# A change to a kernel

A Trainium2 kernel in raw Bass. Each change is traced through the code before it is run; then its result is given, and at the end why.

## The inputs

From the reference program:

~~~python
kernel_name = 'mk_xattn_ffn_d1_seqx_r4_8832a4'
~~~

The reference program's inputs, by name, type and shape:

~~~text
x: float32 [16, 128, 256]
ctx_1024: float32 [16, 128, 256]
L0_xattn_w_q: float32 [256, 256]
L0_xattn_b_q: float32 [256]
L0_xattn_w_k: float32 [256, 256]
L0_xattn_b_k: float32 [256]
L0_xattn_w_v: float32 [256, 256]
L0_xattn_b_v: float32 [256]
L0_xattn_w_o: float32 [256, 256]
L0_xattn_b_o: float32 [256]
L0_ffn_W_fc: float32 [1024, 256]
L0_ffn_W_proj: float32 [256, 1024]
~~~

## The kernel

This version passes the check below. Parts that the changes do not touch are left out, as marked.

~~~python
import concourse.bass as bass
import numpy as np
from concourse import mybir
from contextlib import ExitStack
def layout():
    batches, seq, model, heads, ffn = 16, 128, 256, 16, 1024
    return batches, seq, model, heads, model // heads, ffn
def xattn_ffn_program(nc, x, ctx_t, wq_t, wk_t, wv_t, wo_t, wfc_t, wproj_t, qk_bias, b_v, b_o, out):
    F32, F32R = mybir.dt.float32, mybir.dt.float32r
    BF16, F16, I32 = mybir.dt.bfloat16, mybir.dt.float16, mybir.dt.int32
    ALU = mybir.AluOpType
    ACT = mybir.ActivationFunctionType
    AX = mybir.AxisListType
    B, S, D, H, DH, F = layout()
    P = 128
    GB = 2
    G = B // GB
    GT = GB * S
    C = D // P
    FC = F // P
    FI = FC // 2
    HQ = 4
    NQ = H // HQ
    GQ = GB * NQ
    PARTS = 3
    KINDS = 2
    PART_ROWS = [[0, 0, 0, 1, 1, 2], [0, 1, 2, 0, 1, 0]]
    BLOCKS = len(PART_ROWS[0])
    ROWS = BLOCKS * DH
    ROWS_M = ROWS + PARTS
    QKB = 3
    VB = 3
    PB = 3
    VW = PARTS * DH + 1
    HB = H // 2
    STEPS, BETA, THRESHOLD = 5, 0.9, 1.0
    EPS = 1e-5
    SCALE = DH ** -0.5
    T_S1, T_MSPLIT, T_MT = -8, -4, -3
    T_ST, T_PLO, T_PV, T_OEV, T_OT, T_OP = 0, 1, 2, 6, 7, 9
    T_NORM1, T_CTX, T_XT = -18, -17, -16
    T_QK = [-13, -14]
    T_V, T_XB = -10, -1
    T_DEV2, T_NORM2, T_XT2 = 15, 17, 18
    T_G = [20, 22, 24, 26]
    T_H = [23, 25, 27, 29]
    T_Y, T_LIF, T_SPT = 30, [31, 32, 33, 35, 37], 38
    T_STATS1, T_DEV1, T_ONES, T_WO = -14, -12, [-14, 2, 10], -2
    T_FC, T_PROJ = 4, 8
    QUARTERS = range(T_NORM1, (G - 1) * GQ + T_SPT + 2)
    def at(u, start, step, count):
        i, rest = divmod(u - start, step)
        return i if rest == 0 and 0 <= i < count else None
    def group_at(u, start):
        return at(u, start, GQ, G)
    def batch_at(u, start):
        return at(u, start, NQ, B)
    def quarter_at(u, start):
        return at(u, start, 1, B * NQ)
    ctx = ExitStack()
    with ctx:
        def sb(name, shape, dt):
            return ctx.enter_context(nc.sbuf_tensor(name, shape, dt))
        def pb(name, shape, dt):
            return ctx.enter_context(nc.psum_tensor(name, shape, dt))
        def sem(name):
            return ctx.enter_context(nc.semaphore(name))
        X = sb("X", [P, B, D], F32)
# ... lines 69 to 77 left out
        Q = sb("Q", [P, QKB, H, GT], BF16)
        K = sb("K", [P, QKB, H, GT], BF16)
        V = sb("V", [P, VB, GB, H, VW], BF16)
# ... lines 81 to 83 left out
        m_parts = sb("m_parts", [P, PARTS, H], BF16)
# ... lines 85 to 87 left out
        inv_sum = sb("inv_sum", [P, H], F32)
        att = sb("att", [P, D], F32)
        att_hi = sb("att_hi", [P, C, S], F32R)
        att_lo = sb("att_lo", [P, C, S], F32R)
        x2_hi = sb("x2_hi", [P, C, GT], F32R)
        x2_lo = sb("x2_lo", [P, C, GT], F32R)
        h_f32 = sb("h_f32", [P, 2, GT], F32)
        h_hi = sb("h_hi", [P, 2, 2, GT], F32R)
        h_lo = sb("h_lo", [P, 2, 2, GT], F32R)
        y_in = sb("y_in", [P, C, GT], F32)
        mem = sb("mem", [P, C, GT], F32)
        fired = sb("fired", [P, STEPS, C, GT], BF16)
        w_sizes = [("k", C, D), ("q", C, D), ("v", C, D), ("o", C, D), ("fc", C, F), ("proj", FC, D)]
        q_space = Q[:, QKB - 1, :, :].rearrange("p h t -> p (h t)").bitcast(F32)
        W_raw = {n: q_space[:, C * D * i:C * D * (i + 1)].rearrange("p (c w) -> p c w", c=C)
                 for i, (n, c, w) in enumerate(w_sizes[0:4])}
        W_raw.update({n: sb(f"w_{n}_raw", [P, c, w], F32)[:, :, :] for n, c, w in w_sizes[4:]})
        W_hi = {n: sb(f"w_{n}_hi", [P, c, w], F32R) for n, c, w in w_sizes}
        W_lo = {n: sb(f"w_{n}_lo", [P, c, w], F32R) for n, c, w in w_sizes}
        WS = 512
        W_SLICES = C * F // WS
# ... lines 109 to 112 left out
        ident_bf = sb("ident_bf", [P, P], BF16)
# ... lines 114 to 124 left out
        p_g = pb("p_g", [P, 2, GT], F32)
        p_y = pb("p_y", [P, C, GT], F32)
        p_mm = pb("p_mm", [P, 512], F32)
        p_heads = p_o[:, :, 0:HB * VW].rearrange("p b (h d) -> p b h d", h=HB)
        att_heads = att[:, :].rearrange("p (b h d) -> p b h d", b=2, h=HB)
        inv_heads = inv_sum[:, :].rearrange("p (b h) -> p b h", b=2)
        p_t_bf = p_t[:, :].bitcast(BF16)
        x_in = [sem("x_in_first"), sem("x_in_half"), sem("x_in_rest")]
        ctx_in, w_in = sem("ctx_in"), {n: sem(f"w_in_{n}") for n, _, _ in w_sizes}
        bias_qk_in, bias_v_in, bias_o_in = sem("bias_qk_in"), sem("bias_v_in"), sem("bias_o_in")
        w_hi_done = {n: sem(f"w_hi_{n}") for n, _, _ in w_sizes}
        w_lo_done = {n: sem(f"w_lo_{n}") for n, _, _ in w_sizes}
        ident_step, ident_done = sem("ident_step"), sem("ident_done")
        k_ones_done, v_ones_done = sem("k_ones_done"), sem("v_ones_done")
        norm_step, lif_step, att_step = sem("norm_step"), sem("lif_step"), sem("att_step")
        msplit_step, h_step = sem("msplit_step"), sem("h_step")
        dev1_done, dev2_done = sem("dev1_done"), sem("dev2_done")
        xn_done, xt_done, xt_hi_done, xt_lo_done = (sem(n) for n in ("xn_done", "xt_done", "xt_hi_done", "xt_lo_done"))
        ctx_hi_done, ctx_lo_done = sem("ctx_hi_done"), sem("ctx_lo_done")
        qk_done, qk_a, qk_r, qk_b, qk_c, stacked = (
            [sem(n + k) for k in ("_q", "_k")] for n in ("done", "part_a", "rest", "part_b", "part_c", "stacked"))
        v_done, v_a, v_r, v_r2, v_b, v_c = (sem(n) for n in ("v_done", "v_a", "v_r", "v_r2", "v_b", "v_c"))
        s_done, max_done, msplit_done = sem("s_done"), sem("max_done"), sem("msplit_done")
        mt_done, mcopy_done, mrow_in = sem("mt_done"), sem("mcopy_done"), sem("mrow_in")
        st_done, exp_done, plo_done, plo_pool_done, pv_done = (
            sem(n) for n in ("st_done", "exp_done", "plo_done", "plo_pool_done", "pv_done"))
        inv_done = sem("inv_done")
        o_read, att_done, ot_done, ot_hi, ot_lo = (sem(n) for n in ("o_read", "att_done", "ot_done", "ot_hi", "ot_lo"))
        o_done, xb_done, x1_done, stats2_done = (sem(n) for n in ("o_done", "xb_done", "x1_done", "stats2_done"))
        xn2_done, xt2_done, xt2_hi, xt2_lo = (sem(n) for n in ("xn2_done", "xt2_done", "xt2_hi", "xt2_lo"))
        relu_done = sem("relu_done")
        g_done, h_hi_done, h_lo_done, h_done = (sem(n) for n in ("g_done", "h_hi_done", "h_lo_done", "h_done"))
        y_done, fired_done, spt_done, fin_done = (sem(n) for n in ("y_done", "fired_done", "spt_done", "fin_done"))
        out_done = sem("out_done")
        def w_slice(w, n, s):
            whole = w[n] if w is W_raw else w[n][:, :, :]
            return whole.rearrange("p c w -> p (c w)")[:, WS * s:WS * (s + 1)]
        block = ctx.enter_context(nc.Block())
        @block.sync
        def _(sp):
            def load_w(n, w):
                sp.dma_start(W_raw[n], w.rearrange("(c p) w -> p c w", p=P)).then_inc(w_in[n], 16)
            def load_x(b0, b1, done):
                sp.dma_start(X[:, b0:b1, :], x[b0:b1, :, :].rearrange("b s d -> s b d")).then_inc(done, 16)
            def load_ctx(g):
                if g:
                    sp.wait_ge(ctx_hi_done, g)
                    sp.wait_ge(ctx_lo_done, g)
                sp.dma_start(ctx_raw[:, :, :], ctx_t[:, GT * g:GT * (g + 1)].rearrange("(c p) t -> p c t", p=P))\
                    .then_inc(ctx_in, 16)
            load_x(0, GB, x_in[0])
            load_ctx(0)
            load_w("k", wk_t)
            load_w("q", wq_t)
            sp.dma_start(bias_qk[:, :], qk_bias).then_inc(bias_qk_in, 16)
            load_x(GB, B // 2, x_in[1])
            load_w("v", wv_t)
            sp.dma_start(bias_v[:, :], b_v.partition_broadcast(P)).then_inc(bias_v_in, 16)
            sp.dma_start(bias_o[:, :], b_o.partition_broadcast(P)).then_inc(bias_o_in, 16)
            load_x(B // 2, B, x_in[2])
            load_w("o", wo_t)
            load_w("fc", wfc_t)
            load_w("proj", wproj_t)
            for u in QUARTERS:
                for kind in range(KINDS):
                    g = group_at(u, T_QK[kind] + 2)
                    if g is not None:
                        if g == QKB - 1:
                            for n, _, _ in w_sizes[0:4]:
                                sp.wait_ge(w_hi_done[n], 1)
                                sp.wait_ge(w_lo_done[n], 1)
                        if g >= QKB:
                            sp.wait_ge(st_done, GQ * (g - QKB + 1))
                        for part, ready in enumerate((qk_a[kind], qk_b[kind], qk_c[kind])):
                            sp.wait_ge(ready, C * (g + 1) if part == 0 else g + 1)
                            for r, p in enumerate(PART_ROWS[kind]):
                                if p == part:
                                    dst = (Q, K)[kind][DH * r:DH * (r + 1), g % QKB, :, :]
                                    sp.dma_start(dst.rearrange("d (h m) t -> d h (m t)", m=C),
                                                 parts[:, kind, part, :, :].rearrange("p m t -> p (m t)"))\
                                        .then_inc(stacked[kind], 16)
                g = group_at(u, T_CTX + 2)
                if g is not None and g + 1 < G:
                    load_ctx(g + 1)
                g = group_at(u, T_SPT + 1)
                if g is not None:
                    sp.wait_ge(fin_done, g + 1)
                    sp.dma_start(out[GB * g:GB * (g + 1), :, :].rearrange("b s d -> s b d"),
                                 X[:, GB * g:GB * (g + 1), :]).then_inc(out_done, 16)
            sp.wait_ge(out_done, 16 * G)
        @block.gpsimd
        def _(pool):
            msplit_steps = [0]
            def msplit_tick(ins):
                msplit_steps[0] += 1
                ins.then_inc(msplit_step, 1)
                pool.wait_ge(msplit_step, msplit_steps[0])
            def split_lo(n, s):
                pool.wait_ge(w_hi_done[n], s + 1)
                nc.gpsimd.tensor_tensor(w_slice(W_lo, n, s), w_slice(W_raw, n, s),
                                        w_slice(W_hi, n, s).bitcast(F32), ALU.subtract).then_inc(w_lo_done[n], 1)
            def ones_of_k(b, ones_before):
                pool.wait_ge(*ones_before)
                rows = K[ROWS:ROWS_M, b, :, :].rearrange("p h t -> p (h t)").bitcast(F32)
                two_ones = float(np.array([0x3f803f80], np.uint32).view(np.float32)[0])
                nc.gpsimd.memset(rows, two_ones).then_inc(k_ones_done, 1)
                pool.wait_ge(k_ones_done, b + 1)
            nc.gpsimd.memset(ident[:, :], 0.0).then_inc(ident_step, 1)
            pool.wait_ge(ident_step, 1)
            nc.gpsimd.affine_select(out=ident[:, :], in_=ident[:, :], compare_op=ALU.not_equal, fill=1.0,
                                    base=0, pattern=[[-1, P]], channel_multiplier=1).then_inc(ident_done, 1)
            nc.gpsimd.memset(V[:, :, :, :, DH:DH + 1], 1.0).then_inc(v_ones_done, 1)
            for u in QUARTERS:
                n = batch_at(u, T_MSPLIT)
                if n is not None:
                    pool.wait_ge(max_done, NQ * (n + 1))
                    if n:
                        pool.wait_ge(mt_done, n)
                    m = row_max[:, n % 3, :]
                    msplit_tick(nc.gpsimd.tensor_scalar(m_rest[:, :], m, -1.0, None, ALU.mult))
                    msplit_tick(nc.gpsimd.tensor_scalar(m_parts[:, 0, :], m_rest[:, :], 1.0, None, ALU.mult))
                    msplit_tick(nc.gpsimd.tensor_tensor(m_rest[:, :], m_rest[:, :], m_parts[:, 0, :], ALU.subtract))
                    msplit_tick(nc.gpsimd.tensor_scalar(m_parts[:, 1, :], m_rest[:, :], 1.0, None, ALU.mult))
                    nc.gpsimd.tensor_tensor(m_parts[:, 2, :], m_rest[:, :], m_parts[:, 1, :],
                                            ALU.subtract).then_inc(msplit_done, 1)
                i = quarter_at(u, T_PLO)
                if i is not None and i % 2:
                    pool.wait_ge(exp_done, i + 1)
                    nc.gpsimd.tensor_tensor(prob_lo[:, i % PB, :], prob[:, i % PB, :], prob_hi[:, i % PB, :],
                                            ALU.subtract).then_inc(plo_pool_done, 1)
                g = group_at(u, T_CTX + 1)
                if g is not None:
                    pool.wait_ge(ctx_hi_done, g + 1)
                    if g:
                        pool.wait_ge(v_done, g)
                    nc.gpsimd.tensor_tensor(ctx_lo[:, :, :], ctx_raw[:, :, :], ctx_hi[:, :, :].bitcast(F32),
                                            ALU.subtract).then_inc(ctx_lo_done, 1)
                    if g == 0:
                        split_lo("k", 0)
                for kind in range(KINDS):
                    g = group_at(u, T_QK[kind] + 2)
                    if g is not None:
                        pool.wait_ge(qk_b[kind], g + 1)
                        nc.gpsimd.tensor_tensor(parts[:, kind, 2, :, :], qk_rest[:, kind, :, :],
                                                parts[:, kind, 1, :, :], ALU.subtract).then_inc(qk_c[kind], 1)
                g = group_at(u, T_V + 2)
                if g is not None:
                    pool.wait_ge(v_a, g + 1)
                    rest = v_rest[:, :, :].rearrange("p k (h d) -> p k h d", h=H)
                    nc.gpsimd.tensor_tensor(rest, rest, V[:, g % VB, :, :, 0:DH], ALU.subtract).then_inc(v_r2, 1)
                g = group_at(u, T_V + 4)
                if g is not None:
                    pool.wait_ge(v_b, g + 1)
                    rest = v_rest[:, :, :].rearrange("p k (h d) -> p k h d", h=H)
                    nc.gpsimd.tensor_tensor(V[:, g % VB, :, :, 2 * DH + 1:VW], rest,
                                            V[:, g % VB, :, :, DH + 1:2 * DH + 1], ALU.subtract).then_inc(v_c, 1)
                g = group_at(u, T_XB)
                if g is not None:
                    if g == 0:
                        pool.wait_ge(bias_o_in, 16)
                    pool.wait_ge(xn_done, GB * (g + 1))
                    xs = X[:, GB * g:GB * (g + 1), :]
                    nc.gpsimd.tensor_tensor(xs, xs, bias_o[:, :].unsqueeze(1).to_broadcast([P, GB, D]),
                                            ALU.add).then_inc(xb_done, 1)
                for j in range(FI):
                    g = group_at(u, T_G[j] + 1)
                    if g is not None:
                        i = FI * g + j
                        pool.wait_ge(h_hi_done, i + 1)
                        nc.gpsimd.tensor_tensor(h_lo[:, i % 2, :, :], h_f32[:, :, :], h_hi[:, i % 2, :, :].bitcast(F32),
                                                ALU.subtract).then_inc(h_lo_done, 1)
                if u == T_ONES[0]:
                    ones_of_k(0, (w_lo_done["k"], 1))
                if u == T_QK[0] + 1:
                    split_lo("v", 0)
                if u == T_WO:
                    split_lo("o", 0)
# ... lines 302 to 310 left out
        def _(act):
            h_steps = [0]
            def h_tick(ins):
                h_steps[0] += 1
                ins.then_inc(h_step, 1)
                act.wait_ge(h_step, h_steps[0])
            def copy(dst, src):
                return nc.scalar.activation(dst, src, ACT.Copy)
            def split_hi(n, s):
                act.wait_ge(w_in[n], 16)
                copy(w_slice(W_hi, n, s), w_slice(W_raw, n, s)).then_inc(w_hi_done[n], 1)
            def normalise(dst, k, b, done):
                nc.scalar.activation(dst, X[:, b, :], ACT.Identity, bias=shift[:, k, b:b + 1],
                                     scale=rstd[:, k, b:b + 1]).then_inc(done, 1)
            act.wait_ge(ctx_in, 16)
            copy(ctx_hi[:, :, :], ctx_raw[:, :, :]).then_inc(ctx_hi_done, 1)
            split_hi("k", 0)
            split_hi("q", 0)
            for u in QUARTERS:
                i = quarter_at(u, T_ST)
                if i is not None:
                    act.wait_ge(st_done, i + 1)
                    if i >= PB:
                        act.wait_ge(pv_done, i - PB + 1)
                    nc.scalar.activation(prob[:, i % PB, :], p_st[:, :], ACT.Exp, scale=SCALE).then_inc(exp_done, 1)
                for j in range(FI):
                    g = group_at(u, T_G[j] + 1)
                    if g is not None:
                        i = FI * g + j
                        act.wait_ge(relu_done, i + 1)
                        h_tick(nc.scalar.activation(h_f32[:, :, :], h_f32[:, :, :], ACT.Square))
                        if i >= 2:
                            act.wait_ge(h_done, i - 1)
                        copy(h_hi[:, i % 2, :, :], h_f32[:, :, :]).then_inc(h_hi_done, 1)
                g = group_at(u, T_Y)
                if g is not None:
                    act.wait_ge(h_done, FI * (g + 1))
                    if g:
                        act.wait_ge(fired_done, g)
                    copy(y_in[:, :, :], p_y[:, :, :]).then_inc(y_done, 1)
                for kind in range(KINDS):
                    g = group_at(u, T_QK[kind] + 1)
                    if g is not None:
                        act.wait_ge(qk_r[kind], C * (g + 1))
                        copy(parts[:, kind, 1, :, :], qk_rest[:, kind, :, :]).then_inc(qk_b[kind], 1)
                rest = v_rest[:, :, :].rearrange("p k (h d) -> p k h d", h=H)
                g = group_at(u, T_V + 1)
                if g is not None:
                    act.wait_ge(v_r, g + 1)
                    if g >= VB:
                        act.wait_ge(pv_done, GQ * (g - VB + 1))
                    copy(V[:, g % VB, :, :, 0:DH], rest).then_inc(v_a, 1)
                g = group_at(u, T_V + 3)
                if g is not None:
                    act.wait_ge(v_r2, g + 1)
                    copy(V[:, g % VB, :, :, DH + 1:2 * DH + 1], rest).then_inc(v_b, 1)
                g = group_at(u, T_CTX)
                if g:
                    act.wait_ge(ctx_in, 16 * (g + 1))
                    act.wait_ge(v_done, g)
                    copy(ctx_hi[:, :, :], ctx_raw[:, :, :]).then_inc(ctx_hi_done, 1)
                for j in range(FI):
                    g = group_at(u, T_G[j])
                    if g is not None:
                        i = FI * g + j
                        act.wait_ge(g_done, i + 1)
                        if i:
                            act.wait_ge(h_lo_done, i)
                        nc.scalar.activation(h_f32[:, :, :], p_g[:, :, :], ACT.Relu).then_inc(relu_done, 1)
                n = batch_at(u, T_OT)
                if n is not None:
                    act.wait_ge(ot_done, n + 1)
                    if n:
                        act.wait_ge(o_done, n)
                    copy(att_hi[:, :, :], p_t[:, 0:D].rearrange("p (c s) -> p c s", c=C)).then_inc(ot_hi, 1)
                for kind in range(KINDS):
                    g = group_at(u, T_QK[kind])
# ... lines 388 to 397 left out
                if g is not None:
                    act.wait_ge(xt_done, g + 1)
                    if g:
                        act.wait_ge(qk_done[0], g)
                    copy(xt_hi[:, :, :], p_t[:, :].rearrange("p (c t) -> p c t", c=C)).then_inc(xt_hi_done, 1)
                g = group_at(u, T_XT2)
                if g is not None:
                    act.wait_ge(xt2_done, g + 1)
                    if g:
                        act.wait_ge(g_done, FI * g)
                    copy(x2_hi[:, :, :], p_t[:, :].rearrange("p (c t) -> p c t", c=C)).then_inc(xt2_hi, 1)
                n = batch_at(u, T_MT)
                if n is not None:
                    act.wait_ge(mt_done, n + 1)
                    if n >= 2:
                        act.wait_ge(mrow_in, 16 * (n - 1))
                    copy(m_rows[:, n % 2, :], p_t_bf[0:PARTS * H, 0:S]).then_inc(mcopy_done, 1)
                    act.wait_ge(mcopy_done, n + 1)
                    g, k = divmod(n, GB)
# ... lines 417 to 419 left out
                if g is not None:
                    act.wait_ge(dev1_done, 2 if g else 1)
                    if g:
                        act.wait_ge(xt_done, g)
# ... lines 424 to 436 left out
                if T_FC <= u < T_FC + W_SLICES:
                    split_hi("fc", u - T_FC)
                if T_PROJ <= u < T_PROJ + W_SLICES:
                    split_hi("proj", u - T_PROJ)
        @block.vector
        def _(dve):
            norm_steps, lif_steps = [0], [0]
            def norm_tick(ins):
                norm_steps[0] += 1
                ins.then_inc(norm_step, 1)
            def norm_settle():
                dve.wait_ge(norm_step, norm_steps[0])
            def lif_tick(ins):
                lif_steps[0] += 1
                ins.then_inc(lif_step, 1)
            def lif_settle():
                dve.wait_ge(lif_step, lif_steps[0])
            def deviation(k, b0, b1, s, done):
                v, y, t, bits = (a[:, k, b0:b1] for a in (var_eps, rstd, newton, guess))
                norm_settle()
                if s == 0:
                    ins = nc.vector.tensor_scalar(v, mean_var[:, k, b0:b1, 1], EPS, None, ALU.add)
                elif s == 1:
                    ins = nc.vector.tensor_scalar(bits, v.bitcast(I32), 1, None, ALU.logical_shift_right)
                elif s == 2:
                    ins = nc.vector.tensor_scalar(bits, bits, -1, 0x5f3759df, ALU.mult, ALU.add)
                elif s < DEV_STEPS - 1:
                    i, part = divmod(s - 3, 3)
                    a = y if i else bits.bitcast(F32)
                    if part == 0:
                        ins = nc.vector.tensor_tensor(t, a, a, ALU.mult)
                    elif part == 1:
                        ins = nc.vector.scalar_tensor_tensor(out=t, in0=t, scalar=-0.5, in1=v,
                                                             op0=ALU.mult, op1=ALU.mult)
                    else:
                        ins = nc.vector.scalar_tensor_tensor(out=y, in0=t, scalar=1.5, in1=a,
                                                             op0=ALU.add, op1=ALU.mult)
                else:
                    nc.vector.scalar_tensor_tensor(out=shift[:, k, b0:b1], in0=mean_var[:, k, b0:b1, 0], scalar=-1.0,
                                                   in1=y, op0=ALU.mult, op1=ALU.mult).then_inc(done, 1)
                    return
                norm_tick(ins)
            DEV_STEPS = 13
            def statistics(b0, b1):
                for b in range(b0, b1):
                    norm_tick(nc.vector.bn_stats(stats[:, 0, b, :], X[:, b, :]))
            def aggregate(b0, b1):
                norm_settle()
                for b in range(b0, b1):
                    norm_tick(nc.vector.bn_aggr(mean_var[:, 0, b, :], stats[:, 0, b, :]))
            def deviation2(u, slot):
                for quarter in range(3):
                    g = group_at(u, T_DEV2 + quarter)
                    if g is not None:
                        s = 5 * quarter + slot
                        if s < GB:
                            b = GB * g + s
                            dve.wait_ge(stats2_done, b + 1)
                            norm_tick(nc.vector.bn_aggr(mean_var[:, 1, b, :], stats[:, 1, b, :]))
                        else:
                            deviation(1, GB * g, GB * (g + 1), s - GB, dev2_done)
            def membrane(u, part):
                y, m = y_in[:, :, :], mem[:, :, :]
                for t in range(STEPS):
                    g = group_at(u, T_LIF[t])
                    if g is None:
                        continue
                    if t == 0:
                        if part == 2:
                            dve.wait_ge(y_done, g + 1)
                            if g:
                                dve.wait_ge(spt_done, g)
                            lif_tick(nc.vector.tensor_scalar(fired[:, t, :, :], y, THRESHOLD, None, ALU.is_gt))
                        continue
                    lif_settle()
                    if part == 0:
                        lif_tick(nc.vector.scalar_tensor_tensor(out=m, in0=y if t == 1 else m, scalar=BETA, in1=y,
                                                                op0=ALU.mult, op1=ALU.add))
                    elif part == 1:
                        lif_tick(nc.vector.tensor_tensor(m, m, fired[:, t - 1, :, :], ALU.subtract))
                    else:
                        ins = nc.vector.tensor_scalar(fired[:, t, :, :], m, THRESHOLD, None, ALU.is_gt)
                        if t < STEPS - 1:
                            lif_tick(ins)
                        else:
                            ins.then_inc(fired_done, 1)
            dve.wait_ge(x_in[0], 16)
            statistics(0, GB)
            aggregate(0, GB)
            for s in range(DEV_STEPS):
                deviation(0, 0, GB, s, dev1_done)
            dve.wait_ge(ident_done, 1)
            nc.vector.tensor_copy(ident_bf[:, :], ident[:, :]).then_inc(ident_done, 1)
            dve.wait_ge(w_hi_done["q"], 1)
            nc.vector.tensor_tensor(w_slice(W_lo, "q", 0), w_slice(W_raw, "q", 0),
                                    w_slice(W_hi, "q", 0).bitcast(F32), ALU.subtract).then_inc(w_lo_done["q"], 1)
            dve.wait_ge(x_in[1], 16)
            statistics(GB, B // 2)
            for u in QUARTERS:
                n = batch_at(u, T_OEV)
                if n is not None:
                    dve.wait_ge(pv_done, NQ * (n + 1))
                    if n:
                        dve.wait_ge(ot_done, n)
                    nc.vector.tensor_copy(att_heads, p_heads[:, :, :, 0:DH]).then_inc(att_step, 1)
                    nc.vector.reciprocal(inv_heads, p_heads[:, :, :, DH]).then_inc(inv_done, 1)
                n = batch_at(u, T_OEV)
                if n is not None:
                    dve.wait_ge(att_step, 2 * n + 1)
                    nc.vector.tensor_tensor(att_heads, att_heads, p_heads[:, :, :, DH + 1:2 * DH + 1],
                                            ALU.add).then_inc(att_step, 1)
                i = quarter_at(u, T_S1)
                if i is not None:
                    n, q = divmod(i, NQ)
                    if q == 0 and n >= 3:
                        dve.wait_ge(msplit_done, n - 2)
                    dve.wait_ge(s_done, i + 1)
                    nc.vector.tensor_reduce(row_max[:, n % 3, HQ * q:HQ * (q + 1)], p_s[:, :, :],
                                            AX.X, ALU.max).then_inc(max_done, 1)
                deviation2(u, 0)
                n = batch_at(u, T_OEV)
                if n is not None:
                    dve.wait_ge(att_step, 2 * n + 2)
                    nc.vector.tensor_tensor(att_heads, att_heads, p_heads[:, :, :, 2 * DH + 1:VW],
                                            ALU.add).then_inc(o_read, 1)
                g = group_at(u, T_V + 1)
                if g is not None:
                    if g == 0:
                        dve.wait_ge(bias_v_in, 16)
# ... lines 566 to 568 left out
                    nc.vector.tensor_tensor(v_rest[:, :, :], p_mm[:, :].rearrange("p (k d) -> p k d", k=GB),
                                            bias_v[:, :].unsqueeze(1).to_broadcast([P, GB, D]),
                                            ALU.add).then_inc(v_r, 1)
                for kind in range(KINDS):
                    g = group_at(u, T_QK[kind] + 1)
                    if g is not None:
# ... lines 575 to 577 left out
                        for m in range(C):
                            nc.vector.scalar_tensor_tensor(out=qk_rest[:, kind, m, :], in0=p_mm[:, GT * m:GT * (m + 1)],
                                                           scalar=bias_qk[:, C * kind + m:C * kind + m + 1],
                                                           in1=parts[:, kind, 0, m, :],
                                                           op0=ALU.add, op1=ALU.subtract).then_inc(qk_r[kind], 1)
                n = batch_at(u, T_OT + 1)
                if n is not None:
                    dve.wait_ge(ot_hi, n + 1)
                    nc.vector.tensor_tensor(att_lo[:, :, :], p_t[:, 0:D].rearrange("p (c s) -> p c s", c=C),
                                            att_hi[:, :, :].bitcast(F32), ALU.subtract).then_inc(ot_lo, 1)
                membrane(u, 0)
                deviation2(u, 1)
                n = batch_at(u, T_OP + 1)
                if n is not None:
                    dve.wait_ge(o_done, n + 1)
                    dve.wait_ge(xb_done, n // GB + 1)
                    nc.vector.tensor_tensor(X[:, n, :], p_mm[:, 0:D], X[:, n, :], ALU.add).then_inc(x1_done, 1)
                g = group_at(u, T_XT + 1)
                if g is not None:
                    dve.wait_ge(xt_hi_done, g + 1)
                    nc.vector.tensor_tensor(xt_lo[:, :, :], p_t[:, :].rearrange("p (c t) -> p c t", c=C),
                                            xt_hi[:, :, :].bitcast(F32), ALU.subtract).then_inc(xt_lo_done, 1)
                g = group_at(u, T_XT2 + 1)
                if g is not None:
                    dve.wait_ge(xt2_hi, g + 1)
                    nc.vector.tensor_tensor(x2_lo[:, :, :], p_t[:, :].rearrange("p (c t) -> p c t", c=C),
                                            x2_hi[:, :, :].bitcast(F32), ALU.subtract).then_inc(xt2_lo, 1)
                g = group_at(u, T_SPT + 1)
                if g is not None:
# ... lines 607 to 639 left out
        def _(pe):
            t_reader, mm_reader = [], []
            def free(reader):
                if reader:
                    pe.wait_ge(*reader)
            def product(dst, w, x, first, last):
                nc.tensor.matmul(dst, w[0], x[0], start=first, stop=False)
                nc.tensor.matmul(dst, w[0], x[1], start=False, stop=False)
                return nc.tensor.matmul(dst, w[1], x[0], start=False, stop=last)
            def transposed(src):
                for c in range(C):
                    for k in range(GB):
                        cols = slice(GT * c + S * k, GT * c + S * (k + 1))
                        last = nc.tensor.transpose(p_t[:, cols], src[:, k, P * c:P * (c + 1)], ident[:, :])
                return last
            for u in QUARTERS:
# ... lines 656 to 747 left out
                if g is not None:
# ... lines 749 to 751 left out
                    for k in range(GB):
                        toks = slice(S * k, S * (k + 1))
                        for c in range(C):
                            last = product(p_mm[:, D * k:D * (k + 1)], (ctx_hi[:, c, toks], ctx_lo[:, c, toks]),
                                           (W_hi["v"][:, c, :], W_lo["v"][:, c, :]), c == 0, c == C - 1)
                    last.then_inc(v_done, 1)
                    mm_reader = (v_r, g + 1)
                n = batch_at(u, T_OT)
                if n is not None:
                    pe.wait_ge(att_done, n + 1)
                    free(t_reader)
                    for c in range(C):
                        last = nc.tensor.transpose(p_t[:, S * c:S * (c + 1)], att[:, P * c:P * (c + 1)], ident[:, :])
                    last.then_inc(ot_done, 1)
                    t_reader = (ot_lo, n + 1)
                i = quarter_at(u, T_PV)
                if i is not None:
                    n, q = divmod(i, NQ)
                    g, k = divmod(n, GB)
                    if q == 0 and n:
                        pe.wait_ge(o_read, n)
                    if q == 0 and k == 0:
                        pe.wait_ge(v_c, g + 1)
                        if g == 0:
                            pe.wait_ge(v_ones_done, 1)
                    if i % 2 == 0:
                        pe.wait_ge(plo_done, i // 2 + 1)
                    else:
                        pe.wait_ge(plo_pool_done, i // 2 + 1)
                    for j in range(HQ):
                        bank, h = divmod(HQ * q + j, HB)
# ... lines 783 to 785 left out
                        last = nc.tensor.matmul(p_heads[:, bank, h, :], prob_lo[:, i % PB, S * j:S * (j + 1)], v,
                                                start=False, stop=True)
                    last.then_inc(pv_done, 1)
                g = group_at(u, T_XT)
                if g is not None:
                    if g == 0:
                        pe.wait_ge(ident_done, 1)
                    pe.wait_ge(xn_done, GB * (g + 1))
                    free(t_reader)
                    transposed(xn).then_inc(xt_done, 1)
                    t_reader = (xt_lo_done, g + 1)
                g = group_at(u, T_XT2)
                if g is not None:
                    pe.wait_ge(xn2_done, GB * (g + 1))
                    free(t_reader)
                    transposed(xn2).then_inc(xt2_done, 1)
                    t_reader = (xt2_lo, g + 1)
                n = batch_at(u, T_MT)
                if n is not None:
                    if n == 0:
                        pe.wait_ge(ident_done, 2)
                    pe.wait_ge(msplit_done, n + 1)
                    free(t_reader)
                    nc.tensor.transpose(p_t_bf[0:PARTS * H, 0:S], m_parts[:, :, :].rearrange("p a h -> p (a h)"),
                                        ident_bf[:, :]).then_inc(mt_done, 1)
                    t_reader = (mcopy_done, n + 1)
                g = group_at(u, T_SPT)
                if g is not None:
                    pe.wait_ge(fired_done, g + 1)
                    free(t_reader)
                    for k in range(GB):
                        for m in range(C):
                            for t in range(STEPS):
                                last = nc.tensor.matmul(p_t[:, D * k + P * m:D * k + P * (m + 1)],
                                                        fired[:, t, m, S * k:S * (k + 1)], ident_bf[:, :],
                                                        start=t == 0, stop=t == STEPS - 1)
                    last.then_inc(spt_done, 1)
                    t_reader = (fin_done, g + 1)
def kernel(**inputs):
    import concourse.bacc as bacc
    from concourse.bass_utils import run_bass_kernel_spmd
    B, S, D, H, DH, F = layout()
    C = D // 128
    a = {n: np.asarray(v) for n, v in inputs.items()}
    def by_dim(w):
        return w.reshape(H // C, C, DH, -1).transpose(1, 2, 0, 3).reshape(D, -1)
    b_q = by_dim(a["L0_xattn_b_q"][:, None]).reshape(C, 128)
    b_k = by_dim(a["L0_xattn_b_k"][:, None]).reshape(C, 128)
    arrays = {
        "x": a["x"],
        "ctx_t": a["ctx_1024"].reshape(B * S, D).T,
        "wq_t": by_dim(a["L0_xattn_w_q"]).T,
        "wk_t": by_dim(a["L0_xattn_w_k"]).T,
        "wv_t": a["L0_xattn_w_v"].T,
        "wo_t": a["L0_xattn_w_o"].T,
        "wfc_t": a["L0_ffn_W_fc"].T,
        "wproj_t": a["L0_ffn_W_proj"].T,
        "qk_bias": np.concatenate([b_q, b_k]).T,
        "b_v": a["L0_xattn_b_v"],
        "b_o": a["L0_xattn_b_o"],
    }
    arrays = {n: np.ascontiguousarray(v) for n, v in arrays.items()}
    nc = bacc.Bacc("TRN2", target_bir_lowering=False, num_devices=1)
    args = [nc.dram_tensor(n, v.shape, mybir.dt.from_np(v.dtype), kind="ExternalInput").ap()
            for n, v in arrays.items()]
    out = nc.dram_tensor("out", (B, S, D), mybir.dt.float32, kind="ExternalOutput").ap()
    xattn_ffn_program(nc, *args, out)
    r = run_bass_kernel_spmd(nc, [arrays], core_ids=[0])
    return r.results[0]["out"]
~~~

## The check

Each version is built for the chip and then run in the instruction-level simulator with its race detector on. The run must end, and the outputs must be finite and agree with the reference within bounds. A version can fail by a data race, a semaphore race, a deadlock, NaN or inf, wrong values, a read of memory that it has not written, or a refusal by the build. The simulator fills memory that was never written with NaN and refuses most reads of bytes that still belong to an earlier tile.

## Change 1, to the kernel above

~~~diff
--- before.py
+++ after.py
@@ -44,7 +44,8 @@
     T_DEV2, T_NORM2, T_XT2 = 15, 17, 18
     T_G = [20, 22, 24, 26]
     T_H = [23, 25, 27, 29]
-    T_Y, T_LIF, T_SPT = 30, [31, 32, 33, 35, 37], 38
+    T_Y, T_LIF, T_SPT = 30, [30, 31, 33, 35, 37], 38
+    T_FIRED = [31, 32, 34, 36, 38]
     T_STATS1, T_DEV1, T_ONES, T_WO = -14, -12, [-14, 2, 10], -2
     T_FC, T_PROJ = 4, 8
     QUARTERS = range(T_NORM1, (G - 1) * GQ + T_SPT + 2)
@@ -91,11 +92,11 @@
         att_lo = sb("att_lo", [P, C, S], F32R)
         x2_hi = sb("x2_hi", [P, C, GT], F32R)
         x2_lo = sb("x2_lo", [P, C, GT], F32R)
-        h_f32 = sb("h_f32", [P, 2, GT], F32)
+        h_f32 = sb("h_f32", [P, 2, 2, GT], F32)
         h_hi = sb("h_hi", [P, 2, 2, GT], F32R)
         h_lo = sb("h_lo", [P, 2, 2, GT], F32R)
         y_in = sb("y_in", [P, C, GT], F32)
-        mem = sb("mem", [P, C, GT], F32)
+        mem = sb("mem", [P, 2, C, GT], F32)
         fired = sb("fired", [P, STEPS, C, GT], BF16)
         w_sizes = [("k", C, D), ("q", C, D), ("v", C, D), ("o", C, D), ("fc", C, F), ("proj", FC, D)]
         q_space = Q[:, QKB - 1, :, :].rearrange("p h t -> p (h t)").bitcast(F32)
@@ -136,7 +137,7 @@
         w_lo_done = {n: sem(f"w_lo_{n}") for n, _, _ in w_sizes}
         ident_step, ident_done = sem("ident_step"), sem("ident_done")
         k_ones_done, v_ones_done = sem("k_ones_done"), sem("v_ones_done")
-        norm_step, lif_step, att_step = sem("norm_step"), sem("lif_step"), sem("att_step")
+        norm_step, decay_done, mem_done, att_step = (sem(n) for n in ("norm_step", "decay_done", "mem_done", "att_step"))
         msplit_step, h_step = sem("msplit_step"), sem("h_step")
         dev1_done, dev2_done = sem("dev1_done"), sem("dev2_done")
         xn_done, xt_done, xt_hi_done, xt_lo_done = (sem(n) for n in ("xn_done", "xt_done", "xt_hi_done", "xt_lo_done"))
@@ -148,7 +149,7 @@
         mt_done, mcopy_done, mrow_in = sem("mt_done"), sem("mcopy_done"), sem("mrow_in")
         st_done, exp_done, plo_done, plo_pool_done, pv_done = (
             sem(n) for n in ("st_done", "exp_done", "plo_done", "plo_pool_done", "pv_done"))
-        inv_done = sem("inv_done")
+        att_a, inv_done = sem("att_a"), sem("inv_done")
         o_read, att_done, ot_done, ot_hi, ot_lo = (sem(n) for n in ("o_read", "att_done", "ot_done", "ot_hi", "ot_lo"))
         o_done, xb_done, x1_done, stats2_done = (sem(n) for n in ("o_done", "xb_done", "x1_done", "stats2_done"))
         xn2_done, xt2_done, xt2_hi, xt2_lo = (sem(n) for n in ("xn2_done", "xt2_done", "xt2_hi", "xt2_lo"))
@@ -156,6 +157,15 @@
         g_done, h_hi_done, h_lo_done, h_done = (sem(n) for n in ("g_done", "h_hi_done", "h_lo_done", "h_done"))
         y_done, fired_done, spt_done, fin_done = (sem(n) for n in ("y_done", "fired_done", "spt_done", "fin_done"))
         out_done = sem("out_done")
+        def spike_step(eng, ops, g, t):
+            if t == 0:
+                eng.wait_ge(y_done, g + 1)
+                if g:
+                    eng.wait_ge(spt_done, g)
+            else:
+                eng.wait_ge(mem_done, (STEPS - 1) * g + t)
+            src = mem[:, t % 2, :, :] if t else y_in[:, :, :]
+            ops.tensor_scalar(fired[:, t, :, :], src, THRESHOLD, 1.0, ALU.is_gt, ALU.mult).then_inc(fired_done, 1)
         def w_slice(w, n, s):
             whole = w[n] if w is W_raw else w[n][:, :, :]
             return whole.rearrange("p c w -> p (c w)")[:, WS * s:WS * (s + 1)]
@@ -247,6 +257,10 @@
                     msplit_tick(nc.gpsimd.tensor_scalar(m_parts[:, 1, :], m_rest[:, :], 1.0, None, ALU.mult))
                     nc.gpsimd.tensor_tensor(m_parts[:, 2, :], m_rest[:, :], m_parts[:, 1, :],
                                             ALU.subtract).then_inc(msplit_done, 1)
+                for t in range(STEPS):
+                    g = group_at(u, T_FIRED[t])
+                    if g is not None and g < G - 1:
+                        spike_step(pool, nc.gpsimd, g, t)
                 i = quarter_at(u, T_PLO)
                 if i is not None and i % 2:
                     pool.wait_ge(exp_done, i + 1)
@@ -291,8 +305,8 @@
                     if g is not None:
                         i = FI * g + j
                         pool.wait_ge(h_hi_done, i + 1)
-                        nc.gpsimd.tensor_tensor(h_lo[:, i % 2, :, :], h_f32[:, :, :], h_hi[:, i % 2, :, :].bitcast(F32),
-                                                ALU.subtract).then_inc(h_lo_done, 1)
+                        nc.gpsimd.tensor_tensor(h_lo[:, i % 2, :, :], h_f32[:, i % 2, :, :],
+                                                h_hi[:, i % 2, :, :].bitcast(F32), ALU.subtract).then_inc(h_lo_done, 1)
                 if u == T_ONES[0]:
                     ones_of_k(0, (w_lo_done["k"], 1))
                 if u == T_QK[0] + 1:
@@ -333,20 +347,26 @@
                     if i >= PB:
                         act.wait_ge(pv_done, i - PB + 1)
                     nc.scalar.activation(prob[:, i % PB, :], p_st[:, :], ACT.Exp, scale=SCALE).then_inc(exp_done, 1)
+                n = batch_at(u, T_OEV)
+                if n is not None:
+                    act.wait_ge(pv_done, NQ * (n + 1))
+                    if n:
+                        act.wait_ge(ot_done, n)
+                    copy(att_heads, p_heads[:, :, :, 0:DH]).then_inc(att_a, 1)
                 for j in range(FI):
                     g = group_at(u, T_G[j] + 1)
                     if g is not None:
                         i = FI * g + j
                         act.wait_ge(relu_done, i + 1)
-                        h_tick(nc.scalar.activation(h_f32[:, :, :], h_f32[:, :, :], ACT.Square))
+                        h_tick(nc.scalar.activation(h_f32[:, i % 2, :, :], h_f32[:, i % 2, :, :], ACT.Square))
                         if i >= 2:
                             act.wait_ge(h_done, i - 1)
-                        copy(h_hi[:, i % 2, :, :], h_f32[:, :, :]).then_inc(h_hi_done, 1)
+                        copy(h_hi[:, i % 2, :, :], h_f32[:, i % 2, :, :]).then_inc(h_hi_done, 1)
                 g = group_at(u, T_Y)
                 if g is not None:
                     act.wait_ge(h_done, FI * (g + 1))
                     if g:
-                        act.wait_ge(fired_done, g)
+                        act.wait_ge(fired_done, STEPS * g)
                     copy(y_in[:, :, :], p_y[:, :, :]).then_inc(y_done, 1)
                 for kind in range(KINDS):
                     g = group_at(u, T_QK[kind] + 1)
@@ -374,9 +394,9 @@
                     if g is not None:
                         i = FI * g + j
                         act.wait_ge(g_done, i + 1)
-                        if i:
-                            act.wait_ge(h_lo_done, i)
-                        nc.scalar.activation(h_f32[:, :, :], p_g[:, :, :], ACT.Relu).then_inc(relu_done, 1)
+                        if i >= 2:
+                            act.wait_ge(h_lo_done, i - 1)
+                        nc.scalar.activation(h_f32[:, i % 2, :, :], p_g[:, :, :], ACT.Relu).then_inc(relu_done, 1)
                 n = batch_at(u, T_OT)
                 if n is not None:
                     act.wait_ge(ot_done, n + 1)
@@ -440,17 +460,12 @@
                     split_hi("proj", u - T_PROJ)
         @block.vector
         def _(dve):
-            norm_steps, lif_steps = [0], [0]
+            norm_steps = [0]
             def norm_tick(ins):
                 norm_steps[0] += 1
                 ins.then_inc(norm_step, 1)
             def norm_settle():
                 dve.wait_ge(norm_step, norm_steps[0])
-            def lif_tick(ins):
-                lif_steps[0] += 1
-                ins.then_inc(lif_step, 1)
-            def lif_settle():
-                dve.wait_ge(lif_step, lif_steps[0])
             def deviation(k, b0, b1, s, done):
                 v, y, t, bits = (a[:, k, b0:b1] for a in (var_eps, rstd, newton, guess))
                 norm_settle()
@@ -496,30 +511,24 @@
                         else:
                             deviation(1, GB * g, GB * (g + 1), s - GB, dev2_done)
             def membrane(u, part):
-                y, m = y_in[:, :, :], mem[:, :, :]
                 for t in range(STEPS):
                     g = group_at(u, T_LIF[t])
                     if g is None:
                         continue
-                    if t == 0:
-                        if part == 2:
-                            dve.wait_ge(y_done, g + 1)
-                            if g:
-                                dve.wait_ge(spt_done, g)
-                            lif_tick(nc.vector.tensor_scalar(fired[:, t, :, :], y, THRESHOLD, None, ALU.is_gt))
-                        continue
-                    lif_settle()
-                    if part == 0:
-                        lif_tick(nc.vector.scalar_tensor_tensor(out=m, in0=y if t == 1 else m, scalar=BETA, in1=y,
-                                                                op0=ALU.mult, op1=ALU.add))
-                    elif part == 1:
-                        lif_tick(nc.vector.tensor_tensor(m, m, fired[:, t - 1, :, :], ALU.subtract))
-                    else:
-                        ins = nc.vector.tensor_scalar(fired[:, t, :, :], m, THRESHOLD, None, ALU.is_gt)
-                        if t < STEPS - 1:
-                            lif_tick(ins)
-                        else:
-                            ins.then_inc(fired_done, 1)
+                    y, old, new = y_in[:, :, :], mem[:, (t - 1) % 2, :, :], mem[:, t % 2, :, :]
+                    if part == 0 and t:
+                        if g < G - 1 and t > 2:
+                            dve.wait_ge(fired_done, STEPS * g + t - 1)
+                        if t > 1:
+                            dve.wait_ge(mem_done, (STEPS - 1) * g + t - 1)
+                        nc.vector.scalar_tensor_tensor(out=new, in0=y if t == 1 else old, scalar=BETA, in1=y,
+                                                       op0=ALU.mult, op1=ALU.add).then_inc(decay_done, 1)
+                    elif part == 1 and t:
+                        dve.wait_ge(decay_done, (STEPS - 1) * g + t)
+                        dve.wait_ge(fired_done, STEPS * g + t)
+                        nc.vector.tensor_tensor(new, new, fired[:, t - 1, :, :], ALU.subtract).then_inc(mem_done, 1)
+                    elif part == 2 and g == G - 1:
+                        spike_step(dve, nc.vector, g, t)
             dve.wait_ge(x_in[0], 16)
             statistics(0, GB)
             aggregate(0, GB)
@@ -535,16 +544,10 @@
             for u in QUARTERS:
                 n = batch_at(u, T_OEV)
                 if n is not None:
-                    dve.wait_ge(pv_done, NQ * (n + 1))
-                    if n:
-                        dve.wait_ge(ot_done, n)
-                    nc.vector.tensor_copy(att_heads, p_heads[:, :, :, 0:DH]).then_inc(att_step, 1)
-                    nc.vector.reciprocal(inv_heads, p_heads[:, :, :, DH]).then_inc(inv_done, 1)
-                n = batch_at(u, T_OEV)
-                if n is not None:
-                    dve.wait_ge(att_step, 2 * n + 1)
+                    dve.wait_ge(att_a, n + 1)
                     nc.vector.tensor_tensor(att_heads, att_heads, p_heads[:, :, :, DH + 1:2 * DH + 1],
                                             ALU.add).then_inc(att_step, 1)
+                    nc.vector.reciprocal(inv_heads, p_heads[:, :, :, DH]).then_inc(inv_done, 1)
                 i = quarter_at(u, T_S1)
                 if i is not None:
                     n, q = divmod(i, NQ)
@@ -556,7 +559,7 @@
                 deviation2(u, 0)
                 n = batch_at(u, T_OEV)
                 if n is not None:
-                    dve.wait_ge(att_step, 2 * n + 2)
+                    dve.wait_ge(att_step, n + 1)
                     nc.vector.tensor_tensor(att_heads, att_heads, p_heads[:, :, :, 2 * DH + 1:VW],
                                             ALU.add).then_inc(o_read, 1)
                 g = group_at(u, T_V + 1)
@@ -800,18 +803,9 @@
                     free(t_reader)
                     transposed(xn2).then_inc(xt2_done, 1)
                     t_reader = (xt2_lo, g + 1)
-                n = batch_at(u, T_MT)
-                if n is not None:
-                    if n == 0:
-                        pe.wait_ge(ident_done, 2)
-                    pe.wait_ge(msplit_done, n + 1)
-                    free(t_reader)
-                    nc.tensor.transpose(p_t_bf[0:PARTS * H, 0:S], m_parts[:, :, :].rearrange("p a h -> p (a h)"),
-                                        ident_bf[:, :]).then_inc(mt_done, 1)
-                    t_reader = (mcopy_done, n + 1)
                 g = group_at(u, T_SPT)
                 if g is not None:
-                    pe.wait_ge(fired_done, g + 1)
+                    pe.wait_ge(fired_done, STEPS * (g + 1))
                     free(t_reader)
                     for k in range(GB):
                         for m in range(C):
@@ -821,6 +815,15 @@
                                                         start=t == 0, stop=t == STEPS - 1)
                     last.then_inc(spt_done, 1)
                     t_reader = (fin_done, g + 1)
+                n = batch_at(u, T_MT)
+                if n is not None:
+                    if n == 0:
+                        pe.wait_ge(ident_done, 2)
+                    pe.wait_ge(msplit_done, n + 1)
+                    free(t_reader)
+                    nc.tensor.transpose(p_t_bf[0:PARTS * H, 0:S], m_parts[:, :, :].rearrange("p a h -> p (a h)"),
+                                        ident_bf[:, :]).then_inc(mt_done, 1)
+                    t_reader = (mcopy_done, n + 1)
 def kernel(**inputs):
     import concourse.bacc as bacc
     from concourse.bass_utils import run_bass_kernel_spmd
~~~

### Trace

1. Hunks in order.
- Schedule: `T_LIF` becomes [30, 31, 33, 35, 37]; `T_FIRED` = [31, 32, 34, 36, 38] is new.
- `h_f32` gains a slot dimension (+2 KiB per partition), `mem` gains one (+2 KiB).
- Semaphores: `lif_step` goes; `decay_done`, `mem_done` and `att_a` come.
- `spike_step` is new: it writes `fired[t]` from `y_in` or `mem[t % 2]` and increments `fired_done`.
- Pool: `spike_step` for g < 7; `h_lo` reads `h_f32[i % 2]`.
- Act: copy of `att_heads` from `p_heads`, with `att_a`; Square, `h_hi` and Relu use slot i % 2; the y copy waits for `fired_done` at STEPS * g; Relu waits for `h_lo_done` at i - 1.
- DVE: `membrane` is rewritten; the OEV copy is gone; the reciprocal follows the first add.
- PE: the SPT wait becomes STEPS * (g + 1); the MT block moves below SPT.

2. `h_f32` slots. Is a slot rewritten too early? Relu i=2 writes slot 0, last read by Square(0), the `h_hi` copy(0) and Pool's subtraction(0). The wait is `h_lo_done` at 1. Pool's subtraction(0) waits for `h_hi_done` at 1, which follows Square through `h_tick`. For i=31, the wait at 30 covers subtraction 29 of slot 1. The line `act.wait_ge(h_lo_done, i - 1)` closes it. `p_g` still follows `g_done` and `relu_done` as before.

3. Attention evacuation. Act waits for `pv_done` at 4(n+1), and for `ot_done` at n before overwriting `att`. DVE's first add waits for `att_a` at n+1, so Act and DVE do not touch the `p_o` banks together here. The second add waits for `att_step` at n+1; there is now one increment per batch, so n=0 gives 1 and n=15 gives 16. The reciprocal sits in the DVE queue between the adds, and `o_read` comes from the later add. The Trainium skill's PSUM page calls the ScalarE and VectorE queues strict FIFO, and its Vector page says the next op does not start until the pipe empties, so the reciprocal has read by then. PE's next PV waits for `o_read` at n. Nothing stays open here.

4. `fired_done` now has two incrementers. Can DVE's increments for g=7 mix with Pool's? Pool supplies 1 to 35. DVE's t=0 spike for g=7 waits for `y_done` at 8, and Act's eighth copy waits for `fired_done` at 35. The values 36 to 40 are therefore DVE's alone, and no wait can be met by the wrong increment.

5. `mem` slots inside one group. At t=3 the decay writes `mem[1]`, which spike 1 reads. The wait is 5g+2, which is the count after spikes 0 and 1. At t=4 the wait is 5g+3, after spike 2, which read `mem[0]`. At t=2 the slot `mem[0]` was last read in the group before by spike 4. The t=2 decay waits for `mem_done` at 4g+1, whose subtraction waited for `fired_done` at 5g+1, so spike 4 of g-1 is past. At t=1, `mem[1]` was last read by spike 3 of g-1 and by decay 4 on DVE; the subtraction at t=4 of g-1 waited for `fired_done` at 5(g-1)+4, so spike 3 is past. The new slots hold.

6. Who orders the read of `y_in` at t=1? The instruction is `scalar_tensor_tensor(out=new, in0=y if t == 1 else old, scalar=BETA, in1=y, ...)`. The writer is Act: `copy(y_in[:, :, :], p_y[:, :, :]).then_inc(y_done, 1)`. Before the change, DVE's t=0 step waited for `y_done` at g+1 in every group and then settled through `lif_step`. Now the waits in part 0 are `if g < G - 1 and t > 2` and `if t > 1`. At t=1 neither applies. The only `y_done` wait left on the DVE queue is in `spike_step`, which DVE calls only under `part == 2 and g == G - 1`; for g = 0 to 6 Pool takes it.

7. Could another wait on the DVE queue imply `y_done`? For g=0 the decay is at u=31. There DVE first waits for `s_done` at 40, and for `v_done` perhaps in lines left out. PE's order at u=31 is left out, so PE might have waited for `y_done` before those matmuls, because p_y is reused from T_H[0]+8 = 31. That leaves g=0 undecided, so a late group settles it.

8. g=6: Act's y copy is at u = 30+48 = 78 and DVE's decay t=1 at u = 79. Before `membrane(79, 0)` DVE has:
- OEV: last at 6+60 = 66.
- T_S1: last at -8+63 = 55.
- `deviation2`: last quarter at 17+56 = 73.
- V and QK work: last at -9+56 = 47.
- OT+1: last at 68. OP+1: last at 70.
- XT2+1: last at 19+56 = 75.
- SPT+1: u=79 holds g=5, but it stands after `membrane(u, 0)`.

At u=78 none of the printed blocks applies either. The last printed membrane work is g=5, t=4 at u = 37+40 = 77: decay, then a subtraction after `fired_done` at 29.

9. Act's y copy for g=6 waits for `fired_done` at 30. That is Pool's spike t=4 of g=5, which waits for `mem_done` at 24, the subtraction just named. So DVE issues that subtraction and can go on to decay `y_in` for g=6, while Pool still has a spike to do and Act a copy after it. The read and the write have no order, and the read would normally come first with the y of group 5. The left-out DVE lines 607 to 639 are unchanged; at u=77 and 78 no tagged work printed elsewhere would bring a `y_done` wait into them. The subtraction at t=1 waits for `fired_done` at 5g+1, which implies `y_done`, but it follows the decay and does not protect its read.

10. Remaining places. The MT and SPT blocks never meet in one u: T_MT + 4n is odd and T_SPT + 8g is even, so moving the block changes no order. Pool's spike reads and writes SBUF only, so the PSUM ban does not apply. Spike 0 rewriting `fired[0]` waits for `spt_done` at g. Spikes 1 to 4 follow through the Pool queue and `mem_done`. No cycle appears: Act's y wait at 5g needs Pool's spikes at u = 38 + 8(g-1), which is 30+8g, the same u, and they need only DVE work from 37 + 8(g-1).

11. Weighing. One fault is found: the t=1 decay reads `y_in` with no wait for Act's copy, on every schedule for g=6. Stale y would give wrong values too, but the unordered pair of accesses is met first under the race detector. The forecast is a data race on `y_in`.

Verdict before the run: it fails with a data race (chance of passing: 4 in 100).

### Result

The version failed with a data race.

~~~text
RaceCondition: Single-core race (core 0)
READ(y_in) without proper synchronization with prior op WRITE(y_in) which is Activation instruction #166, but this READ is only synchronized with Activation instructions through #165.
Prior Instruction I-1191 : ACT Activation wait:S[h_done]>=4 out=[dt.float32@y_in_set:[[512, 128], [1, 512]]] in=[dt.float32@p_y_set:[[512, 128], [1, 512]], 0, 1, 0] func=ActivationFunctionType.Copy  update:S[y_done]++1
Current Instruction I-2173 : DVE TensorScalarPtr out=[dt.float32@mem_set+512:[[1024, 128], [1, 512]]] in=[dt.float32@y_in_set:[[512, 128], [1, 512]], 0.9, dt.float32@y_in_set:[[512, 128], [1, 512]]] op0=AluOpType.mult reverse0=False op1=AluOpType.add reverse1=False apply_transpose=False is_tensor_scalar_addr=False is_scalar_tensor_tensor=True is_tensor_tensor_scan=False negate_second_output=False  update:S[decay_done]++1
~~~

## Trying a fix

Step 6 found this fault. Act #166, I-1191, is the `y_in` copy; its `h_done` wait of 4 fixes g=0, the group step 7 left undecided. DVE I-2173 is the t=1 decay into `mem_set+512`, slot 1. It needs `y_done` at g+1 before it in every group.

~~~diff
--- before.py
+++ after.py
@@ -518,4 +518,6 @@
                     y, old, new = y_in[:, :, :], mem[:, (t - 1) % 2, :, :], mem[:, t % 2, :, :]
                     if part == 0 and t:
+                        if t == 1:
+                            dve.wait_ge(y_done, g + 1)
                         if g < G - 1 and t > 2:
                             dve.wait_ge(fired_done, STEPS * g + t - 1)
~~~

The wait puts the t=1 read after Act's copy; later decays follow on the DVE queue. A deadlock is the new risk, but the copy stands at u=30+8g and the decay at 31+8g. The copy needs `h_done` and `fired_done` at 5g, whose last spike needs DVE work only up to 29+8g. Slots and counts hold as recounted, so the remaining doubt is mostly a second fault behind left-out lines. Chance of passing: 89 in 100.

The patched version passed the check.

The pass confirms the `y_done` wait at t=1 and shows no deadlock, race or wrong value in the simulated check; the patched version was not run on a chip. It cures the fault and keeps the change whole. It gives up no overlap that was allowed, since the decay must follow the copy. In group 7 the wait is redundant: `spike_step` on DVE already waits for `y_done` at 8 before that decay.

## Why change 1 failed

The rule that decides the case comes from the message, and from the Trainium skill's overview: engines run independently and order only through semaphores. Before the change DVE did the t=0 spike itself after waiting for `y_done`, so its own queue put each later read of `y_in` behind Act's copy. A chip would be exposed too (not run): the decay can take unwritten `y_in` in group 0, or the previous group's values in a later group such as g=6, giving wrong membranes.

The trace in hindsight. Steps 6, 8 and 9 decided it: they hold. The numbers recount: decay at u=79 for g=6, Act's copy at u=78, subtraction after `fired_done` at 29. Step 3 is thinner than it reads: the Vector page, after the statement that the next op does not start until the pipe empties, adds that a next op that is not held starts earlier. Its close rests on the in-order queue instead. Step 7 left g=0 undecided because PE and DVE lines are left out; the message settles it. Step 9 leans on left-out DVE lines being unchanged. The clean run of the patched version agrees with the slot, semaphore and cycle checks of steps 2 to 5 and 10.

To carry over. When an operation that carried an engine's only wait for a buffer moves to another engine, list every remaining reader of that buffer on the old engine and find the wait that orders its first read.
